# A change to a kernel

A Trainium2 kernel in raw Bass. Each change is traced through the code before it is run; then its result is given, and at the end why.

## The inputs

From the reference program:

~~~python
kernel_name = 'mk_vit_tower_cls_d1_tok_img1024_r4_01a92c'
~~~

The reference program's inputs, by name, type and shape:

~~~text
x: float32 [16, 96, 96, 3]
cls_tok: float32 [1, 1, 256]
L0_tok_W_proj: float32 [256, 768]
L0_tok_b_proj: float32 [256]
L0_tok_pos_emb: float32 [36, 256]
L0_attn_Wq: float32 [256, 256]
L0_attn_Wk: float32 [256, 256]
L0_attn_Wv: float32 [256, 256]
L0_attn_Wo: float32 [256, 256]
L0_attn_bo: float32 [256]
L0_attn_betas: float32 [1, 4, 1, 1]
L0_attn_mem: float32 [4, 64, 64]
L0_attn_z: float32 [4, 64, 1]
L0_ffn_ln_gamma: float32 [256]
L0_ffn_ln_beta: float32 [256]
L0_ffn_router_w: float32 [8, 256]
L0_ffn_w12: float32 [8, 2048, 256]
L0_ffn_w3: float32 [8, 256, 1024]
~~~

## The kernel

This version passes the check below. Parts that the changes do not touch are left out, as marked.

~~~python
from contextlib import ExitStack
import numpy as np
import concourse.bass as bass
from concourse import mybir
F32 = mybir.dt.float32
F32R = mybir.dt.float32r
BF16 = mybir.dt.bfloat16
U32 = mybir.dt.uint32
ALU = mybir.AluOpType
ACT = mybir.ActivationFunctionType
AX_X = mybir.AxisListType.X
P = 128
D = 256
KD = D // P
IMAGES, SIDE, PATCH, CHANNELS = 16, 96, 16, 3
NPATCH = (SIDE // PATCH) ** 2
S = NPATCH + 1
T = IMAGES * S
KE = PATCH * PATCH * CHANNELS // P
IMG_PER_GROUP = P // S
G_ROWS = IMG_PER_GROUP * S
GROUPS = -(-T // G_ROWS)
ROWS = [min(G_ROWS, T - g * G_ROWS) for g in range(GROUPS)]
HEADS, HD = 4, 64
HALF = T // 2
EXPERTS, TOPK = 8, 2
# ... lines 27 to 34 stand in the diff
EPS = 1e-5
# ... lines 36 to 71 stand in the diff
        def sb1(name, shape, dt=F32):
            return dense.enter_context(nc.sbuf_tensor(name, shape, dt))
        pos = sb1("pos", [G_ROWS, D])
        bias = sb1("bias", [G_ROWS, D])
        ident_bf = sb1("ident_bf", [G_ROWS, G_ROWS], BF16)
# ... lines 77 to 83 stand in the diff
        def in_x_space(rows, a, b, c):
            start = x_taken[0]
            x_taken[0] += a * b * c
            return x_flat[0:rows, start:start + a * b * c].rearrange("p (a b c) -> p a b c", a=a, b=b)
# ... lines 88 to 95 stand in the diff
        head_rows = sb1("head_rows", [2 * HEADS, 2, P])
        head_rows_r = sb1("head_rows_r", [2 * HEADS, 2, P], F32R)
        gate = sb1("gate", [G_ROWS, HEADS])
        keep = sb1("keep", [G_ROWS, HEADS])
        h = sb1("h", [G_ROWS, GROUPS, D])
        hn = sb1("hn", [G_ROWS, GROUPS, D])
# ... lines 102 to 117 left out
        den_split = sb1("den_split", [G_ROWS, GROUPS, 2, HEADS], F32R)
        denT = sb1("denT", [2 * HEADS, T], F32R)
        memgate = in_x_space(P, 1, 2, HALF)[:, 0]
        probs = in_x_space(G_ROWS, 2, HEADS, G_ROWS)
        probsT = in_x_space(G_ROWS, 2, HEADS, G_ROWS)
# ... lines 123 to 130 stand in the diff
        mv2 = sb1("mv2", [G_ROWS, GROUPS, 2])
        var1 = sb1("var1", [G_ROWS, GROUPS])
        var2 = sb1("var2", [G_ROWS, GROUPS])
        rstd1 = sb1("rstd1", [G_ROWS, GROUPS])
        rstd2 = sb1("rstd2", [G_ROWS, GROUPS])
# ... lines 136 to 148 stand in the diff
        in_ident = sem("in_ident")
        in_w = sem("in_w")
# ... lines 151 to 161 left out
        in_ffn = sem("in_ffn")
# ... lines 163 to 198 left out
        h2_done = sem("h2_done")
        h2_stored = sem("h2_stored")
# ... lines 201 to 226 stand in the diff
        hid_done = sem("hid_done")
        down_done = sem("down_done")
        yT_done = sem("yT_done")
        y_in_psum = sem("y_in_psum")
        yw_done = [sem(f"yw_done{s}") for s in range(2)]
        scattered = [[sem(f"scattered{b}_{s}") for s in range(2)] for b in range(2)]
        def cols(g):
            return slice(g * G_ROWS, g * G_ROWS + ROWS[g])
        WIDE = [(m, n) for m in range(2) for n in range(2)]
        def half(n):
            return slice(n * HALF, (n + 1) * HALF)
        S_BANK = ((0, 1), (2, 3))
# ... lines 239 to 245 stand in the diff
            for g in range(GROUPS):
                sp.dma_start(x_sb[:, g, :, :], xT[g]).then_inc(in_x[g], 16)
                if g == 0:
                    sp.dma_start(pos[:, :], pos_cls).then_inc(in_pos, 16)
                    sp.dma_start(bias[:, :], bias_rows).then_inc(in_pos, 16)
            sp.dma_start(mask[:, :], c_mask).then_inc(in_attn, 16)
            sp.dma_start(bo_b[:, :], bo.partition_broadcast(G_ROWS)).then_inc(in_attn, 16)
            sp.dma_start(gate[:, :], betas.partition_broadcast(G_ROWS)).then_inc(in_attn, 16)
# ... lines 254 to 274 stand in the diff
                sp.dma_start(w12[e % 3][:, :], w12T[e]).then_inc(w12_in[e % 3], 16)
                sp.wait_ge(down_done, FC * (e - 1))
                sp.dma_start(w3[e % 2][:, :, :], w3T[e]).then_inc(w3_in[e % 2], 16)
            for b in range(2):
                for s in range(2):
                    sp.wait_ge(scattered[b][s], 16 * EXPERTS // 2)
            sp.wait_ge(h2_stored, 16 * GROUPS)
        @block.tensor
        def _(pe):
            E_BANK, T_BANK, V_BANK = (0, 1), (2, 3), (4, 5)
            def embed(g):
# ... lines 286 to 291 left out
                for k in range(KE):
# ... lines 293 to 297 left out
                    mm = pe.matmul(o, x_lo[g % 2][:, k, :], wp_hi[:, k, :], start=False, stop=(k == KE - 1))
                mm.then_inc(embed_done, 1)
            def turn_hn(g):
# ... lines 301 to 306 left out
                for k in range(KD):
                    tr = pe.transpose(bank[T_BANK[g % 2]][:, k * P:k * P + R], hn[0:R, g, k * P:(k + 1) * P], ident[0:R, 0:R])
                tr.then_inc(hnT_in_psum, 1)
            def value(g):
# ... lines 311 to 319 left out
                for k in range(KD):
                    pe.matmul(o, hnT_hi[:, k, full], w_hi[:, 2, k, :], start=(k == 0), stop=False)
                    pe.matmul(o, hnT_hi[:, k, full], w_lo[:, 2, k, :], start=False, stop=False)
                    mm = pe.matmul(o, hnT_lo[:, k, full], w_hi[:, 2, k, :], start=False, stop=(k == KD - 1))
# ... lines 324 to 345 left out
            def memory_den():
                pe.wait_ge(v_done, GROUPS)
                for g in range(GROUPS):
                    R = ROWS[g]
                    for m in range(2):
                        if g == 0 or cols(g - 1).stop <= HALF < cols(g).stop:
                            pe.wait_ge(sq_done, (1 if g == 0 else 2) + 2 * m)
                        mm = pe.matmul(bank[4][0:R, g * HEADS:(g + 1) * HEADS], sqT[:, m, cols(g)], z_sb[:, m, :],
                                       start=(m == 0), stop=(m == 1))
                mm.then_inc(den_in_psum, 1)
            def memory_turn():
                pe.wait_ge(den_done, 1)
                for g in range(GROUPS):
                    R = ROWS[g]
                    b, c = g // (GROUPS // 2), g % (GROUPS // 2) * G_ROWS
                    tr = pe.transpose(bank[4 + b][0:2 * HEADS, c:c + R],
# ... lines 362 to 373 left out
            def score(g):
# ... lines 375 to 380 left out
                for hd in range(HEADS):
                    rows = slice(HD * (hd % 2), HD * (hd % 2) + HD)
                    mm = pe.matmul(bank[S_BANK[g % 2][hd % 2]][0:R, (hd // 2) * R:(hd // 2 + 1) * R], qT[rows, hd // 2, cols(g)],
                                   kT[rows, hd // 2, cols(g)], start=False, stop=True, skip_group_check=True)
                mm.then_inc(s_in_psum, 1)
            def turn_probs(g):
# ... lines 387 to 392 left out
                for hd in range(HEADS):
                    tr = pe.transpose(bank[PT_BANK][0:R, hd * R:(hd + 1) * R], probs[0:R, g % 2, hd, 0:R], ident[0:R, 0:R])
                tr.then_inc(pT_in_psum, 1)
            def attend(g):
# ... lines 397 to 400 left out
                for hd in range(HEADS):
                    rows = slice(HD * (hd % 2), HD * (hd % 2) + HD)
                    mm = pe.matmul(bank[PV_BANK][rows, (hd // 2) * R:(hd // 2 + 1) * R],
                                   v_sb[0:R, g, hd * HD:(hd + 1) * HD], probsT[0:R, g % 2, hd, 0:R], start=True, stop=True)
                mm.then_inc(pv_done, 1)
            def project(g):
# ... lines 407 to 410 left out
                for k in range(2):
                    mm = pe.matmul(bank[WO_BANK][0:R, 0:D], aoT[:, g % 2, k, 0:R], w_sb[:, 3, k, :],
                                   start=(k == 0), stop=(k == 1))
                mm.then_inc(wo_done, 1)
            def turn_xn(g):
# ... lines 416 to 424 stand in the diff
                pe.wait_ge(xnT_done, g + 1)
                for k in range(KD):
# ... lines 427 to 432 stand in the diff
            score(0)
            score(1)
# ... lines 435 to 481 stand in the diff
                for part in range(2):
                    o = bank[GU_BANK[step % len(GU_BANK)]][:, part * NS:(part + 1) * NS]
                    for k in range(KD):
                        mm = pe.matmul(o, w[:, part, k, :], xb[b][:, k, :], start=(k == 0), stop=(k == KD - 1))
                mm.then_inc(gate_up_in_psum, 1)
            def down(e, fc):
# ... lines 488 to 493 left out
                for k in range(KD):
                    mm = pe.matmul(bank[YT_BANK[k]][:, 0:NS], w3[e % 2][:, fc, k * P:(k + 1) * P], hid[:, step % 4, :],
                                   start=(fc == 0), stop=(fc == FC - 1))
                mm.then_inc(down_done, 1)
            def turn_y(e):
                pe.wait_ge(yT_done, KD * (e + 1))
                if e >= 1:
                    pe.wait_ge(yw_done[1], e)
                for s, n in enumerate(TILE_SLOTS):
# ... lines 503 to 516 stand in the diff
                        down(e - 1, FC - 2 + fc)
# ... lines 518 to 525 stand in the diff
        @block.scalar
        def _(act):
            act.dma_start(wp_sb[:, :, :], wpT).then_inc(in_embed, 16)
            act.dma_start(ident[:, :], c_ident).then_inc(in_ident, 16)
# ... lines 530 to 574 left out
            def softmax(t):
# ... lines 576 to 579 left out
                for hd in range(HEADS):
                    a = act.activation(probs[0:R, t % 2, hd, 0:R], bank[S_BANK[t % 2][hd % 2]][0:R, (hd // 2) * R:(hd // 2 + 1) * R], ACT.Exp,
                                       bias=negmax[0:R, t, hd:hd + 1], accum_out=psums[0:R, t, hd:hd + 1])
                a.then_inc(exp_done, 1)
            def copy_probsT(g):
                R = ROWS[g]
                act.wait_ge(pT_in_psum, g + 1)
                if g >= 2:
# ... lines 588 to 604 stand in the diff
            act.activation(denT[:, first:T], bank[5][0:2 * HEADS, 0:T - first], ACT.Copy).then_inc(denT_done, 1)
            softmax(0)
            for n in range(len(WIDE)):
                act.wait_ge(mem_in_psum, n + 1)
                if n >= 2:
# ... lines 610 to 627 stand in the diff
                if step >= 2:
                    act.wait_ge(hid_done, step - 1)
                act.activation(sg[:, step % 2, :], bank[GU_BANK[step % len(GU_BANK)]][:, 0:NS], ACT.Silu).then_inc(silu_done, 1)
            def take_yT(e):
                act.wait_ge(down_done, FC * (e + 1))
                if e >= 1:
                    act.wait_ge(y_in_psum, e)
                for k in range(KD):
# ... lines 636 to 655 stand in the diff
                        outputs(e - 1)
                    if e + 1 < EXPERTS and fc == 6:
# ... lines 658 to 661 left out
        def _(dve):
            steps = [0]
            def then(ins):
                steps[0] += 1
# ... lines 666 to 680 stand in the diff
                dve.tensor_scalar(hn[0:R, g, :], h[0:R, g, :], mv1[0:R, g, 0:1], rstd1[0:R, g:g + 1],
                                  ALU.subtract, ALU.mult).then_inc(hn_done, 1)
            def split_x(g):
                dve.wait_ge(x_hi_done, g + 1)
                dve.tensor_tensor(x_lo[g % 2], x_sb[:, g, :, :], x_hi[g % 2].bitcast(F32), ALU.subtract).then_inc(x_lo_done, 1)
# ... lines 686 to 697 left out
            for g in range(GROUPS):
# ... lines 699 to 706 left out
                dve.tensor_scalar(var1[0:R, g:g + 1], mv1[0:R, g, 1:2], EPS, None, ALU.add).then_inc(var1_done, 1)
# ... lines 708 to 711 left out
                norm1(g)
            split_hnT(GROUPS - 1)
# ... lines 714 to 719 stand in the diff
            then(dve.tensor_scalar(keep[:, :], gate[:, :], -1.0, 1.0, ALU.mult, ALU.add))
            for n, (m, hf) in enumerate(WIDE):
                dve.wait_ge(q_done, n + 1)
                dve.tensor_scalar(qneg[:, m, half(hf)], qT[:, m, half(hf)], 0.0, None, ALU.min).then_inc(qneg_done, 1)
            for n, (m, hf) in enumerate(WIDE):
                dve.wait_ge(qexp_done, n + 1)
                dve.scalar_tensor_tensor(out=sqT[:, m, half(hf)], in0=qT[:, m, half(hf)], scalar=0.0,
                                         in1=qneg[:, m, half(hf)], op0=ALU.max, op1=ALU.add).then_inc(sq_done, 1)
            def row_max(g):
# ... lines 729 to 749 left out
            def normalise(g):
# ... lines 751 to 756 left out
            def add_memory(g):
# ... lines 758 to 765 left out
            def residual(g):
# ... lines 767 to 769 left out
                dve.tensor_tensor(h2[0:R, g, :], bank[WO_BANK][0:R, 0:D], h[0:R, g, :], ALU.add).then_inc(h2_done, 1)
                dve.wait_ge(h2_done, g + 1)
                then(dve.bn_stats(stats[0:R, g, :], h2[0:R, g, :]))
                then(dve.bn_aggr(mv2[0:R, g, :], stats[0:R, g, :]))
# ... lines 774 to 860 stand in the diff
                if step >= 4:
                    dve.wait_ge(down_done, step - 3)
                dve.tensor_tensor(hid[:, step % 4, :], bank[GU_BANK[step % len(GU_BANK)]][:, NS:2 * NS], sg[:, step % 2, :],
                                  ALU.mult).then_inc(hid_done, 1)
# ... lines 865 to 880 stand in the diff
            pool.tensor_tensor(wp_lo[:, KE // 2:KE, :], wp_sb[:, KE // 2:KE, :], wp_hi[:, KE // 2:KE, :].bitcast(F32),
                               ALU.subtract).then_inc(wp_lo_done[1], 1)
            pool.wait_ge(in_pos, 32)
            pool.tensor_tensor(pos[:, :], pos[:, :], bias[:, :], ALU.add).then_inc(pos_done, 1)
            pool.wait_ge(consts_set, 1)
            for g in range(GROUPS):
                R = ROWS[g]
                if g < 3:
                    pool.wait_ge(w_hi_done, g + 1)
                    which = (2, 0, 1)[g]
                    pool.tensor_tensor(w_lo[:, which, :, :], w_sb[:, which, :, :], w_hi[:, which, :, :].bitcast(F32),
                                       ALU.subtract).then_inc(w_lo_done, 1)
# ... lines 893 to 895 left out
            for g in range(GROUPS):
# ... lines 897 to 917 stand in the diff
            for e in range(EXPERTS):
                if e >= 1:
                    for s in range(2):
                        pool.wait_ge(scattered[1 - e % 2][s], 16 * ((e - 1) // 2 + 1))
                for s in range(2):
                    scatter(e, s)
def _constants():
    q = np.arange(G_ROWS)
# ... lines 926 to 938 stand in the diff
    import concourse.bacc as bacc
    from concourse.bass_utils import run_bass_kernel_spmd
    side = SIDE // PATCH
    def to_partitions(a, k):
        return a.reshape(k, P, -1).transpose(1, 0, 2)
# ... lines 944 to 956 left out
    weights = [np.asarray(w).T for w in (L0_attn_Wq, L0_attn_Wk, L0_attn_Wv, L0_attn_Wo)]
    arrays = [
        tokens.transpose(0, 3, 2, 1),
        to_partitions(np.asarray(L0_tok_W_proj).T, KE),
        np.tile(image_rows, (IMG_PER_GROUP, 1)),
# ... lines 962 to 968 stand in the diff
    ] + _constants()
    nc = bacc.Bacc("TRN2", target_bir_lowering=False, num_devices=1)
    inputs, args = {}, []
    for n, a in enumerate(arrays):
        a = np.ascontiguousarray(a)
# ... lines 974 to 979 left out
~~~

## The check

Each version is built for the chip and then run in the instruction-level simulator with its race detector on. The run must end, and the outputs must be finite and agree with the reference within bounds. A version can fail by a data race, a semaphore race, a deadlock, NaN or inf, wrong values, a read of memory that it has not written, or a refusal by the build. The simulator fills memory that was never written with NaN and refuses most reads of bytes that still belong to an earlier tile.

## Change 1, to the kernel above

~~~diff
--- before.py
+++ after.py
@@ -27,8 +27,12 @@
 F = 1024
 FC = F // P
 CAP = -(-T * TOPK * 5 // (4 * EXPERTS))
-NS = CAP + CAP % 2
+NS = CAP
 TILE_SLOTS = (P, NS - P)
+LANES = (P, 48)
+ROW = 288
+TOP_AT, TOPI_AT, TOKEN_AT = D, D + 8, D + 16
+AREA = 640
 SCATTER_ROWS = (P, 64)
 PIECE = 2 * KD * P
 STEPS = EXPERTS * FC
@@ -36,36 +40,34 @@
 FAR = 4096.0
 MASKED = -3.0e38
 def vit_tower(nc, xT, wpT, pos_cls, bias_rows, wqkvoT, bo, betas, mem_diag, z4, gamma, beta, routerT, w12T, w3T,
-              c_mask, c_before, c_ident, c_slots, c_token, c_head, out):
+              c_mask, c_before, c_ident, c_token, c_head, c_expert, c_area, out):
     with ExitStack() as ctx:
         def sb(name, shape, dt=F32):
             return ctx.enter_context(nc.sbuf_tensor(name, shape, dt))
         def sem(name):
             return ctx.enter_context(nc.semaphore(name))
         bank = [ctx.enter_context(nc.psum_tensor(f"bank{i}", [P, 512], F32)) for i in range(8)]
-        slot_iota = sb("slot_iota", [G_ROWS, NS])
+        rows_dram = nc.dram_tensor("token_rows", (EXPERTS * AREA, ROW), F32, kind="Internal").ap()
         expert_iota = sb("expert_iota", [G_ROWS, EXPERTS])
-        token_info = sb("token_info", [G_ROWS, GROUPS])
+        expert_of = sb("expert_of", [P, EXPERTS])
         ident = sb("ident", [P, P])
         h2 = sb("h2", [P, GROUPS, D])
-        xn_hi = sb("xn_hi", [G_ROWS, GROUPS, D], F32R)
-        xn_lo = sb("xn_lo", [G_ROWS, GROUPS, D], F32R)
+        rowbuf = sb("rowbuf", [G_ROWS + 1, GROUPS, ROW])
+        rows_in = sb("rows_in", [P, EXPERTS, 2, ROW])
         logits = sb("logits", [G_ROWS, GROUPS, EXPERTS])
-        top = sb("top", [G_ROWS, GROUPS, 8])
-        top_i = sb("top_i", [G_ROWS, GROUPS, 8], U32)
-        top_f = sb("top_f", [G_ROWS, GROUPS, 8])
-        hot0 = sb("hot0", [G_ROWS, GROUPS, EXPERTS])
-        hot1 = sb("hot1", [G_ROWS, GROUPS, EXPERTS])
-        hot = sb("hot", [G_ROWS, GROUPS, EXPERTS])
-        place = sb("place", [G_ROWS, EXPERTS, GROUPS])
-        gap = sb("gap", [G_ROWS, GROUPS])
-        e1 = sb("e1", [G_ROWS, GROUPS])
-        unused = sb("unused", [G_ROWS, GROUPS])
-        p0 = sb("p0", [G_ROWS, GROUPS])
-        p1 = sb("p1", [G_ROWS, GROUPS])
-        wt = sb("wt", [G_ROWS, EXPERTS, GROUPS])
-        wt1 = sb("wt1", [G_ROWS, EXPERTS, GROUPS])
-        info = sb("info", [G_ROWS, EXPERTS, GROUPS, 4], F32R)
+        hots = sb("hots", [G_ROWS, 2, EXPERTS])
+        hot = sb("hot", [G_ROWS, GROUPS, EXPERTS], BF16)
+        placed = sb("placed", [G_ROWS, 2, EXPERTS])
+        dest = sb("dest", [G_ROWS + 1, GROUPS, 2], U32)
+        before_bf = sb("before_bf", [G_ROWS, G_ROWS], BF16)
+        ones_bf = sb("ones_bf", [G_ROWS, G_ROWS], BF16)
+        area_bf = sb("area_bf", [1, EXPERTS], BF16)
+        gamma_t = sb("gamma_t", [P, KD])
+        beta_t = sb("beta_t", [P, KD])
+        chosen = sb("chosen", [P, 2, EXPERTS, 2])
+        gap = sb("gap", [P, EXPERTS, 2])
+        e1 = sb("e1", [P, EXPERTS, 2])
+        unused = sb("unused", [1, 8])
         w12 = [sb(f"w12_{b}", [P, FC * PIECE]) for b in range(2)]
         w3 = [sb(f"w3_{b}", [P, FC, D]) for b in range(2)]
         dense = ExitStack()
@@ -77,7 +79,6 @@
         mask_bf = sb1("mask_bf", [G_ROWS, G_ROWS], BF16)
         mask = sb1("mask", [G_ROWS, G_ROWS])
         before = sb1("before", [G_ROWS, G_ROWS])
-        ones = sb1("ones", [G_ROWS, G_ROWS])
         x_flat = sb1("x_flat", [P, GROUPS * KE * G_ROWS])
         x_sb = x_flat[:, :].rearrange("p (g k c) -> p g k c", g=GROUPS, k=KE)
         x_taken = [0]
@@ -88,8 +89,8 @@
         wp_sb = sb1("wp_sb", [P, KE, D])
         w_sb = sb1("w_sb", [P, 4, KD, D])
         bo_b = sb1("bo_b", [G_ROWS, D])
-        gamma_b = sb1("gamma_b", [G_ROWS, D])
-        beta_b = sb1("beta_b", [G_ROWS, D])
+        area_row = sb1("area_row", [1, EXPERTS])
+        token_info = sb1("token_info", [G_ROWS, GROUPS])
         router_sb = sb1("router_sb", [P, KD, EXPERTS])
         mem_bd = sb1("mem_bd", [P, 2, P])
         z_sb = sb1("z_sb", [P, 2, HEADS])
@@ -123,8 +124,6 @@
         negmax = sb1("negmax", [G_ROWS, GROUPS, HEADS])
         psums = sb1("psums", [G_ROWS, GROUPS, HEADS])
         aoT = in_x_space(P, 2, 2, G_ROWS)
-        xg = hn
-        xn = hn
         xnT = sb1("xnT", [P, 2, KD, G_ROWS])
         stats = sb1("stats", [G_ROWS, GROUPS, 6])
         mv1 = sb1("mv1", [G_ROWS, GROUPS, 2])
@@ -136,13 +135,12 @@
         minus_half = sb1("minus_half", [G_ROWS, 1])
         dense.close()
         w12.append(sb("w12_2", [P, FC * PIECE]))
-        pick = sb("pick", [G_ROWS, GROUPS, NS], F32R)
         xb = [sb(f"xb{b}", [P, KD, NS]) for b in range(2)]
         sg = sb("sg", [P, 2, NS])
         hid = sb("hid", [P, 4, NS])
         yT = sb("yT", [P, KD, NS])
-        w_slot = [sb(f"w_slot{b}", [P, 2]) for b in range(2)]
-        slot_token = [sb(f"slot_token{b}", [P, 2], U32) for b in range(2)]
+        w_slot = sb("w_slot", [P, EXPERTS, 2])
+        slot_token = sb("slot_token", [P, EXPERTS, 2], U32)
         yw = [[sb(f"yw{b}_{s}", [P, D]) for s in range(2)] for b in range(2)]
         in_embed = sem("in_embed")
         in_x = [sem(f"in_x{g}") for g in range(GROUPS)]
@@ -201,26 +199,25 @@
         var2_done = sem("var2_done")
         rstd2_done = sem("rstd2_done")
         xn_done = sem("xn_done")
-        xn_hi_done = sem("xn_hi_done")
-        xn_lo_done = sem("xn_lo_done")
         xnT_in_psum = sem("xnT_in_psum")
         xnT_done = sem("xnT_done")
         logits_in_psum = sem("logits_in_psum")
         logits_read = sem("logits_read")
         hot_done = sem("hot_done")
         count_done = sem("count_done")
-        place_done = sem("place_done")
+        dest_done = sem("dest_done")
+        rows_cleared = sem("rows_cleared")
+        area_cleared = sem("area_cleared")
+        rows_sent = sem("rows_sent")
+        rows_back = [sem(f"rows_back{e}") for e in range(EXPERTS)]
         gap_done = sem("gap_done")
         e1_done = sem("e1_done")
-        info_done = sem("info_done")
         dve_step = sem("dve_step")
         slots_cleared = sem("slots_cleared")
         w12_in = [sem(f"w12_in{b}") for b in range(3)]
         w3_in = [sem(f"w3_in{b}") for b in range(2)]
-        pick_done = sem("pick_done")
-        gather_done = sem("gather_done")
+        xT_in_psum = sem("xT_in_psum")
         xb_done = sem("xb_done")
-        slots_in_psum = sem("slots_in_psum")
         slots_done = sem("slots_done")
         gate_up_in_psum = sem("gate_up_in_psum")
         silu_done = sem("silu_done")
@@ -239,7 +236,6 @@
         PT_BANK = 4
         PV_BANK, WO_BANK = 5, 6
         ROUTER_BANK = 7
-        PLACE_BANK = 3
         block = ctx.enter_context(nc.Block())
         @block.sync
         def _(sp):
@@ -254,21 +250,30 @@
             sp.dma_start(z_sb[:, :, :], z4).then_inc(in_attn, 16)
             sp.dma_start(mem_bd[:, :, :], mem_diag).then_inc(in_attn, 16)
             sp.dma_start(head_rows[:, :, :], c_head).then_inc(in_attn, 16)
+            sp.dma_start(gamma_t[:, :], gamma).then_inc(in_ffn, 16)
+            sp.dma_start(beta_t[:, :], beta).then_inc(in_ffn, 16)
+            sp.dma_start(router_sb[:, :, :], routerT).then_inc(in_ffn, 16)
+            sp.dma_start(before[:, :], c_before).then_inc(in_ffn, 16)
+            sp.dma_start(expert_iota[:, :], c_expert.partition_broadcast(G_ROWS)).then_inc(in_ffn, 16)
+            sp.dma_start(expert_of[:, :], c_expert.partition_broadcast(P)).then_inc(in_ffn, 16)
+            sp.dma_start(area_row[:, :], c_area).then_inc(in_ffn, 16)
+            sp.dma_start(token_info[:, :], c_token).then_inc(in_ffn, 16)
+            sp.wait_ge(rows_cleared, 1)
+            clear_rows = 12
+            sp.dma_start(rows_dram.rearrange("(e r) w -> e (r w)", e=EXPERTS)[:, 0:P // EXPERTS * clear_rows * ROW]
+                         .rearrange("e (q c) -> e q c", q=P // EXPERTS),
+                         rows_in[:, 0:clear_rows // 2, :, :].rearrange("p a s w -> p (a s w)")).then_inc(area_cleared, 16)
             for b in range(2):
                 sp.dma_start(w12[b][:, :], w12T[b]).then_inc(w12_in[b], 16)
                 sp.dma_start(w3[b][:, :, :], w3T[b]).then_inc(w3_in[b], 16)
-                if b == 0:
-                    sp.dma_start(gamma_b[:, :], gamma.partition_broadcast(G_ROWS)).then_inc(in_ffn, 16)
-                    sp.dma_start(beta_b[:, :], beta.partition_broadcast(G_ROWS)).then_inc(in_ffn, 16)
-                    sp.dma_start(router_sb[:, :, :], routerT).then_inc(in_ffn, 16)
-                    sp.dma_start(before[:, :], c_before).then_inc(in_ffn, 16)
-                    sp.dma_start(slot_iota[:, :], c_slots.partition_broadcast(G_ROWS)).then_inc(in_ffn, 16)
-                    sp.dma_start(expert_iota[:, :], c_slots[0:EXPERTS].partition_broadcast(G_ROWS)).then_inc(in_ffn, 16)
-                    sp.dma_start(token_info[:, :], c_token).then_inc(in_ffn, 16)
             for g in range(GROUPS):
                 sp.wait_ge(h2_done, g + 1)
                 sp.dma_start(out[g * G_ROWS:g * G_ROWS + ROWS[g], :], h2[0:ROWS[g], g, :]).then_inc(h2_stored, 16)
-            sp.wait_ge(place_done, 1)
+            sp.wait_ge(rows_sent, 16 * 2 * GROUPS)
+            for e in range(EXPERTS):
+                for lo, hi in ((0, P), (P, P + LANES[1]), (P + LANES[1], NS)):
+                    s, at = lo // P, lo % P
+                    sp.dma_start(rows_in[at:at + hi - lo, e, s, :], rows_dram[e * AREA + lo:e * AREA + hi, :]).then_inc(rows_back[e], 16)
             for e in range(2, EXPERTS):
                 if e >= 3:
                     sp.wait_ge(gate_up_in_psum, FC * (e - 2))
@@ -416,9 +421,9 @@
                 R = ROWS[g]
                 pe.wait_ge(xn_done, g + 1)
                 if g >= 1:
-                    pe.wait_ge(logits_read, g)
+                    pe.wait_ge(dest_done, g)
                 for k in range(KD):
-                    tr = pe.transpose(bank[ROUTER_BANK][:, k * P:k * P + R], xn[0:R, g, k * P:(k + 1) * P], ident[0:R, 0:R])
+                    tr = pe.transpose(bank[ROUTER_BANK][:, k * P:k * P + R], rowbuf[0:R, g, k * P:(k + 1) * P], ident[0:R, 0:R])
                 tr.then_inc(xnT_in_psum, 1)
             def route(g):
                 R = ROWS[g]
@@ -427,6 +432,15 @@
                     mm = pe.matmul(bank[ROUTER_BANK][0:R, 2 * P:2 * P + EXPERTS], xnT[:, g % 2, k, 0:R],
                                    router_sb[:, k, :], start=(k == 0), stop=(k == KD - 1))
                 mm.then_inc(logits_in_psum, 1)
+            def count(g):
+                R = ROWS[g]
+                o = bank[ROUTER_BANK][0:R, 2 * P + EXPERTS:2 * P + 2 * EXPERTS]
+                pe.wait_ge(logits_read, g + 1)
+                pe.matmul(o, ones_bf[0:1, 0:R], area_bf[:, :], start=True, stop=False)
+                for past in range(g):
+                    pe.matmul(o, ones_bf[:, 0:R], hot[:, past, :], start=False, stop=False)
+                pe.wait_ge(hot_done, g + 1)
+                pe.matmul(o, before_bf[0:R, 0:R], hot[0:R, g, :], start=False, stop=True).then_inc(count_done, 1)
             memory_den()
             pe.wait_ge(k_done, 4)
             pe.wait_ge(mask_set, 1)
@@ -435,47 +449,24 @@
             memory_turn()
             memory()
             for t in range(GROUPS + 7):
-                for lag, stage in ((6, route), (3, turn_probs), (4, project), (5, turn_xn), (0, score), (3, attend)):
+                for lag, stage in ((6, route), (3, turn_probs), (4, project), (6, count), (5, turn_xn), (0, score), (3, attend)):
                     if 0 <= t - lag < GROUPS and not (stage == score and t - lag < 2):
                         stage(t - lag)
-            pe.wait_ge(hot_done, 1)
-            for g in range(GROUPS - 1):
-                later = GROUPS - 1 - g
-                pe.matmul(bank[PLACE_BANK][0:G_ROWS, (g + 1) * EXPERTS:GROUPS * EXPERTS].rearrange("p (g e) -> p g e", e=EXPERTS),
-                          ones[:, :], hot[:, g:g + 1, :].broadcast_to([G_ROWS, later, EXPERTS]),
-                          start=(g == 0), stop=False, skip_group_check=True)
-            pe.wait_ge(hot_done, 2)
-            mm = pe.matmul(bank[PLACE_BANK][0:G_ROWS, 0:GROUPS * EXPERTS], before[:, :],
-                           hot[:, :, :].rearrange("p g e -> p (g e)"), start=False, stop=True, skip_group_check=True)
-            mm.then_inc(count_done, 1)
             GU_BANK, YT_BANK, XB_BANK, Y_BANK = (0, 1, 2, 7), (3, 4), 5, 6
-            def gather(e):
+            def turn_x(e):
+                pe.wait_ge(rows_back[e], 48)
                 if e >= 1:
-                    pe.wait_ge(slots_done, e)
+                    pe.wait_ge(xb_done, KD * e)
                 for k in range(KD):
-                    for part, x in enumerate((xn_hi, xn_lo)):
-                        for g in range(GROUPS):
-                            if k == 0 and part == 0 and g % (GROUPS // 2) == 0:
-                                pe.wait_ge(pick_done, 2 * e + 1 + g // (GROUPS // 2))
-                            R = ROWS[g]
-                            mm = pe.matmul(bank[XB_BANK][:, k * NS:(k + 1) * NS], x[0:R, g, k * P:(k + 1) * P], pick[0:R, g, :],
-                                           start=(part == 0 and g == 0), stop=(part == 1 and g == GROUPS - 1))
-                mm.then_inc(gather_done, 1)
-            def slot_info(e):
-                if e == 0:
-                    pe.wait_ge(info_done, 1)
-                    pe.wait_ge(xb_done, 1)
-                for s, n in enumerate(TILE_SLOTS):
-                    for g in range(GROUPS):
-                        R = ROWS[g]
-                        mm = pe.matmul(bank[XB_BANK][0:n, 2 * NS + 4 * s:2 * NS + 4 * s + 4], pick[0:R, g, s * P:s * P + n],
-                                       info[0:R, e, g, :], start=(g == 0), stop=(g == GROUPS - 1))
-                mm.then_inc(slots_in_psum, 1)
+                    for s, n in enumerate(TILE_SLOTS):
+                        tr = pe.transpose(bank[XB_BANK][:, k * D + s * P:k * D + s * P + n], rows_in[0:n, e, s, k * P:(k + 1) * P],
+                                          ident[0:n, 0:n])
+                tr.then_inc(xT_in_psum, 1)
             def gate_up(e, fc):
                 step, b = FC * e + fc, e % 2
                 if fc == 0:
                     pe.wait_ge(w12_in[e % 3], 16 * (e // 3) + 16)
-                    pe.wait_ge(xb_done, e + 1)
+                    pe.wait_ge(xb_done, KD * (e + 1))
                 if step >= len(GU_BANK):
                     pe.wait_ge(hid_done, step - len(GU_BANK) + 1)
                 w = w12[e % 3][:, fc * PIECE:(fc + 1) * PIECE].rearrange("p (n k f) -> p n k f", n=2, k=KD)
@@ -503,14 +494,10 @@
                     for k in range(KD):
                         tr = pe.transpose(bank[Y_BANK][0:n, s * D + k * P:s * D + (k + 1) * P], yT[:, k, s * P:s * P + n], ident[:, :])
                 tr.then_inc(y_in_psum, 1)
-            pe.wait_ge(xn_hi_done, GROUPS)
-            pe.wait_ge(xn_lo_done, GROUPS)
-            gather(0)
+            turn_x(0)
             for e in range(EXPERTS):
                 for fc in range(FC):
                     gate_up(e, fc)
-                    if e == 0 and fc == 0:
-                        slot_info(0)
                     if fc >= 2:
                         down(e, fc - 2)
                     elif e >= 1:
@@ -518,8 +505,7 @@
                     if e >= 1 and fc == 2:
                         turn_y(e - 1)
                     if fc == 5 and e + 1 < EXPERTS:
-                        gather(e + 1)
-                        slot_info(e + 1)
+                        turn_x(e + 1)
             down(EXPERTS - 1, FC - 2)
             down(EXPERTS - 1, FC - 1)
             turn_y(EXPERTS - 1)
@@ -588,17 +574,17 @@
                     act.wait_ge(pv_done, g - 1)
                 act.activation(probsT[0:R, g % 2, :, 0:R], bank[PT_BANK][0:R, 0:HEADS * R].rearrange("p (h c) -> p h c", h=HEADS),
                                ACT.Copy).then_inc(pT_done, 1)
-            def split_xn(g):
-                R = ROWS[g]
-                act.wait_ge(xn_done, g + 1)
-                act.activation(xn_hi[0:R, g, :], xn[0:R, g, :], ACT.Copy).then_inc(xn_hi_done, 1)
             def copy_xnT(g):
                 R = ROWS[g]
                 act.wait_ge(xnT_in_psum, g + 1)
                 if g >= 2:
                     act.wait_ge(logits_in_psum, g - 1)
-                act.activation(xnT[:, g % 2, :, 0:R], bank[ROUTER_BANK][:, 0:2 * P].rearrange("p (k c) -> p k c", k=KD)[:, :, 0:R],
-                               ACT.Copy).then_inc(xnT_done, 1)
+                if g == 0:
+                    act.wait_ge(in_ffn, 128)
+                for k in range(KD):
+                    a = act.activation(xnT[:, g % 2, k, 0:R], bank[ROUTER_BANK][:, k * P:k * P + R], ACT.Identity,
+                                       scale=gamma_t[:, k:k + 1], bias=beta_t[:, k:k + 1])
+                a.then_inc(xnT_done, 1)
             act.wait_ge(denT_in_psum, 1)
             first = GROUPS // 2 * G_ROWS
             act.activation(denT[:, 0:first], bank[4][0:2 * HEADS, 0:first], ACT.Copy).then_inc(denT_done, 1)
@@ -610,18 +596,18 @@
                     act.wait_ge(mem_done, n - 1)
                 act.activation(memgate[:, n % 2, :], bank[4 + n % 2][:, 0:HALF], ACT.Copy).then_inc(memgate_done, 1)
             for t in range(GROUPS + 7):
-                for lag, stage in ((6, split_xn), (1, softmax), (5, copy_xnT), (2, copy_probsT)):
+                for lag, stage in ((1, softmax), (5, copy_xnT), (2, copy_probsT)):
                     if 0 <= t - lag < GROUPS and not (stage == softmax and t - lag < 1):
                         stage(t - lag)
-            act.wait_ge(gap_done, 1)
-            act.activation(e1[:, :], gap[:, :], ACT.Exp).then_inc(e1_done, 1)
             GU_BANK, YT_BANK, XB_BANK, Y_BANK = (0, 1, 2, 7), (3, 4), 5, 6
             def take_tokens(e):
-                act.wait_ge(gather_done, e + 1)
-                if e >= 1:
-                    act.wait_ge(slots_in_psum, e + 1)
-                act.activation(xb[e % 2][:, :, :], bank[XB_BANK][:, 0:KD * NS].rearrange("p (k c) -> p k c", k=KD),
-                               ACT.Copy).then_inc(xb_done, 1)
+                act.wait_ge(xT_in_psum, e + 1)
+                for k in range(KD):
+                    act.activation(xb[e % 2][:, k, :], bank[XB_BANK][:, k * D:k * D + NS], ACT.Identity,
+                                   scale=gamma_t[:, k:k + 1], bias=beta_t[:, k:k + 1]).then_inc(xb_done, 1)
+            def weigh():
+                act.wait_ge(gap_done, 1)
+                act.activation(e1[:, :, :], gap[:, :, :], ACT.Exp).then_inc(e1_done, 1)
             def silu(e, fc):
                 step = FC * e + fc
                 act.wait_ge(gate_up_in_psum, step + 1)
@@ -636,20 +622,22 @@
                     act.activation(yT[:, k, :], bank[YT_BANK[k]][:, 0:NS], ACT.Copy).then_inc(yT_done, 1)
             def outputs(e):
                 b = e % 2
-                act.wait_ge(slots_done, e + 1)
                 act.wait_ge(y_in_psum, e + 1)
                 for s, n in enumerate(TILE_SLOTS):
                     if e == 0:
                         act.wait_ge(slots_cleared, 1)
+                        act.wait_ge(slots_done, 1)
                     if e >= 2:
                         act.wait_ge(scattered[b][s], 16 * (e // 2))
                     act.activation(yw[b][s][0:n, :], bank[Y_BANK][0:n, s * D:(s + 1) * D], ACT.Copy,
-                                   scale=w_slot[b][0:n, s:s + 1]).then_inc(yw_done[s], 1)
-            act.activation(unused[:, :], gap[:, :], ACT.Silu)
+                                   scale=w_slot[0:n, e, s:s + 1]).then_inc(yw_done[s], 1)
+            act.activation(unused[:, :], area_row[:, :], ACT.Silu)
             take_tokens(0)
             for e in range(EXPERTS):
                 for fc in range(FC):
                     silu(e, fc)
+                    if e == 0 and fc == 4:
+                        weigh()
                     if e >= 1 and fc == 1:
                         take_yT(e - 1)
                     if e >= 1 and fc == 3:
@@ -666,15 +654,15 @@
                 ins.then_inc(dve_step, 1)
                 dve.wait_ge(dve_step, steps[0])
             dve.memset(minus_half[:, :], -0.5).then_inc(consts_set, 1)
-            dve.memset(ones[:, :], 1.0)
+            dve.memset(ones_bf[:, :], 1.0)
+            dve.memset(dest[:, :, :], EXPERTS * AREA)
+            then(dve.memset(rowbuf[:, :, :], 0.0))
+            dve.memset(rows_in[:, :, :, :], 0.0).then_inc(rows_cleared, 1)
             dve.wait_ge(in_ident, 16)
             dve.tensor_copy(ident_bf[:, :], ident[0:G_ROWS, 0:G_ROWS])
             dve.memset(logits[:, :, :], 0.0)
-            dve.memset(top[:, :, :], 0.0)
-            dve.memset(top_i[:, :, :], 0)
             dve.memset(den[:, :, :], 1.0)
             dve.memset(hot[:, :, :], 0.0)
-            then(dve.memset(info[:, :, :, :].bitcast(F32), 0.0))
             def norm1(g):
                 R = ROWS[g]
                 dve.wait_ge(rstd1_done, g + 1)
@@ -714,6 +702,10 @@
             dve.wait_ge(in_attn, 96)
             dve.tensor_copy(head_rows_r[:, :, :], head_rows[:, :, :])
             dve.tensor_copy(mask_bf[:, :], mask[:, :]).then_inc(mask_set, 1)
+            dve.wait_ge(in_ffn, 128)
+            dve.tensor_copy(rowbuf[0:G_ROWS, :, TOKEN_AT], token_info[:, :])
+            dve.tensor_copy(before_bf[:, :], before[:, :])
+            dve.tensor_copy(area_bf[:, :], area_row[:, :])
             dve.wait_ge(gate_exp, 1)
             then(dve.tensor_scalar(gate[:, :], gate[:, :], 1.0, None, ALU.add))
             then(dve.reciprocal(gate[:, :], gate[:, :]))
@@ -774,87 +766,57 @@
                 dve.tensor_scalar(var2[0:R, g:g + 1], mv2[0:R, g, 1:2], 1.0 + EPS, EPS * EPS, ALU.mult, ALU.add).then_inc(var2_done, 1)
             def norm2(g):
                 R = ROWS[g]
-                if g == 0:
-                    dve.wait_ge(in_ffn, 112)
-                then(dve.scalar_tensor_tensor(out=xg[0:R, g, :], in0=h2[0:R, g, :], scalar=mv2[0:R, g, 0:1],
-                                              in1=gamma_b[0:R, :], op0=ALU.subtract, op1=ALU.mult))
                 dve.wait_ge(rstd2_done, g + 1)
-                dve.scalar_tensor_tensor(out=xn[0:R, g, :], in0=xg[0:R, g, :], scalar=rstd2[0:R, g:g + 1],
-                                         in1=beta_b[0:R, :], op0=ALU.mult, op1=ALU.add).then_inc(xn_done, 1)
+                dve.tensor_scalar(rowbuf[0:R, g, 0:D], h2[0:R, g, :], mv2[0:R, g, 0:1], rstd2[0:R, g:g + 1],
+                                  ALU.subtract, ALU.mult).then_inc(xn_done, 1)
             def rank(g):
                 R = ROWS[g]
                 dve.wait_ge(logits_in_psum, g + 1)
                 dve.tensor_scalar(logits[0:R, g, :], bank[ROUTER_BANK][0:R, 2 * P:2 * P + EXPERTS], 1e4, -1e4,
                                   ALU.min, ALU.max).then_inc(logits_read, 1)
                 dve.wait_ge(logits_read, g + 1)
-                then(dve.max(top[0:R, g, :], logits[0:R, g, :]))
-                then(dve.max_index(top_i[0:R, g, :], top[0:R, g, :], logits[0:R, g, :]))
-            def choices(g0, g1):
-                R, gs = ROWS[g0], slice(g0, g1)
-                then(dve.tensor_copy(top_f[:, gs, :], top_i[:, gs, :]))
-                hots = expert_iota[:, :].unsqueeze(1).broadcast_to([G_ROWS, g1 - g0, EXPERTS])
-                dve.tensor_tensor(hot0[:, gs, :], hots, top_f[:, gs, 0:1].broadcast_to([G_ROWS, g1 - g0, EXPERTS]), ALU.is_equal)
-                then(dve.tensor_tensor(hot1[:, gs, :], hots, top_f[:, gs, 1:2].broadcast_to([G_ROWS, g1 - g0, EXPERTS]), ALU.is_equal))
-                dve.tensor_tensor(hot[0:R, gs, :], hot0[0:R, gs, :], hot1[0:R, gs, :], ALU.add).then_inc(hot_done, 1)
-            GU_BANK, XB_BANK = (0, 1, 2, 7), 5
-            def choose(e, part):
-                if e >= 1:
-                    dve.wait_ge(gather_done, e)
-                    dve.wait_ge(slots_in_psum, e)
-                gs = slice(part * (GROUPS // 2), (part + 1) * (GROUPS // 2))
-                dve.tensor_tensor(pick[:, gs, :], slot_iota[:, :].unsqueeze(1).broadcast_to([G_ROWS, GROUPS // 2, NS]),
-                                  place[:, e, gs].unsqueeze(2).broadcast_to([G_ROWS, GROUPS // 2, NS]), ALU.is_equal).then_inc(pick_done, 1)
+                top = rowbuf[0:R, g, TOP_AT:TOP_AT + 8]
+                top_i = rowbuf[0:R, g, TOPI_AT:TOPI_AT + 8].bitcast(U32)
+                then(dve.max(top, logits[0:R, g, :]))
+                then(dve.max_index(top_i, top, logits[0:R, g, :]))
+                then(dve.tensor_tensor(hots[0:R, :, :], expert_iota[0:R, :].unsqueeze(1).broadcast_to([R, 2, EXPERTS]),
+                                       top_i[:, 0:2].unsqueeze(2).broadcast_to([R, 2, EXPERTS]), ALU.is_equal))
+                dve.tensor_tensor(hot[0:R, g, :], hots[0:R, 0, :], hots[0:R, 1, :], ALU.add).then_inc(hot_done, 1)
+            def send(g):
+                R = ROWS[g]
+                dve.wait_ge(count_done, g + 1)
+                then(dve.tensor_tensor(placed[0:R, :, :], hots[0:R, :, :],
+                                       bank[ROUTER_BANK][0:R, 2 * P + EXPERTS:2 * P + 2 * EXPERTS].unsqueeze(1).broadcast_to([R, 2, EXPERTS]), ALU.mult))
+                dve.tensor_reduce(dest[0:R, g, :], placed[0:R, :, :], AX_X, ALU.add).then_inc(dest_done, 1)
+            GU_BANK = (0, 1, 2, 7)
             memory_den()
             row_max(0)
             row_max(1)
             for n, (m, hf) in enumerate(WIDE):
                 memory_part(n, m, hf)
             for t in range(GROUPS + 7):
-                for lag, stage in ((5, residual), (4, add_memory), (1, row_max), (6, rank), (5, norm2), (2, normalise)):
+                for lag, stage in ((5, residual), (4, add_memory), (1, row_max), (6, rank), (5, norm2), (6, send), (2, normalise)):
                     if 0 <= t - lag < GROUPS and not (stage == row_max and t - lag < 2):
                         stage(t - lag)
-                if t == GROUPS + 4:
-                    choices(0, GROUPS - 1)
-            choices(GROUPS - 1, GROUPS)
-            dve.wait_ge(count_done, 1)
-            place_gp = place[:, :, :].rearrange("p e g -> p g e")
-            then(dve.scalar_tensor_tensor(out=place_gp, in0=bank[PLACE_BANK][0:G_ROWS, 0:GROUPS * EXPERTS].rearrange("p (g e) -> p g e", e=EXPERTS),
-                                          scalar=1.0, in1=hot[:, :, :], op0=ALU.add, op1=ALU.mult))
-            dve.tensor_scalar(place[:, :, :], place[:, :, :], -1.0, None, ALU.add).then_inc(place_done, 1)
-            dve.wait_ge(place_done, 1)
-            dve.wait_ge(xn_lo_done, GROUPS)
-            choose(0, 0)
-            choose(0, 1)
-            dve.tensor_tensor(gap[:, :], top[:, :, 1], top[:, :, 0], ALU.subtract).then_inc(gap_done, 1)
-            dve.wait_ge(e1_done, 1)
-            then(dve.tensor_scalar(p0[:, :], e1[:, :], 1.0, 1e-12, ALU.add, ALU.add))
-            then(dve.reciprocal(p0[:, :], p0[:, :]))
-            then(dve.tensor_tensor(p1[:, :], p0[:, :], e1[:, :], ALU.mult))
-            wt_gp = wt[:, :, :].rearrange("p e g -> p g e")
-            wt1_gp = wt1[:, :, :].rearrange("p e g -> p g e")
-            dve.tensor_tensor(wt_gp, hot0[:, :, :], p0[:, :].unsqueeze(2).broadcast_to([G_ROWS, GROUPS, EXPERTS]), ALU.mult)
-            then(dve.tensor_tensor(wt1_gp, hot1[:, :, :], p1[:, :].unsqueeze(2).broadcast_to([G_ROWS, GROUPS, EXPERTS]), ALU.mult))
-            then(dve.tensor_tensor(wt[:, :, :], wt[:, :, :], wt1[:, :, :], ALU.add))
-            dve.tensor_copy(info[:, :, :, 0], token_info[:, :].unsqueeze(1).broadcast_to([G_ROWS, EXPERTS, GROUPS]))
-            then(dve.tensor_copy(info[:, :, :, 1], wt[:, :, :]))
-            dve.tensor_tensor(info[:, :, :, 2], wt[:, :, :], info[:, :, :, 1].bitcast(F32), ALU.subtract).then_inc(info_done, 1)
             for b in range(2):
                 for s in range(2):
                     clear_ins = dve.memset(yw[b][s][:, :], 0.0)
-                then(dve.memset(slot_token[b][:, :], int(FAR)))
             clear_ins.then_inc(slots_cleared, 1)
-            def slots(e):
-                b = e % 2
-                dve.wait_ge(slots_in_psum, e + 1)
-                dve.wait_ge(xb_done, e + 1)
-                if e >= 2:
-                    for s in range(2):
-                        dve.wait_ge(scattered[b][s], 16 * (e // 2))
-                for s, n in enumerate(TILE_SLOTS):
-                    raw = bank[XB_BANK][0:n, 2 * NS + 4 * s:2 * NS + 4 * s + 4]
-                    dve.tensor_reduce(w_slot[b][0:n, s:s + 1], raw[:, 1:3], AX_X, ALU.add)
-                    last = dve.tensor_scalar(slot_token[b][0:n, s:s + 1], raw[:, 0:1], FAR, None, ALU.add)
-                last.then_inc(slots_done, 1)
+            def slots_before():
+                for e in range(EXPERTS):
+                    dve.wait_ge(rows_back[e], 48)
+                for k in range(2):
+                    dve.tensor_tensor(chosen[:, k, :, :], rows_in[:, :, :, TOPI_AT + k].bitcast(U32),
+                                      expert_of[:, :].unsqueeze(2).broadcast_to([P, EXPERTS, 2]), ALU.is_equal)
+                dve.tensor_scalar(slot_token[:, :, :], rows_in[:, :, :, TOKEN_AT], FAR, None, ALU.add)
+                dve.tensor_tensor(gap[:, :, :], rows_in[:, :, :, TOP_AT + 1], rows_in[:, :, :, TOP_AT], ALU.subtract).then_inc(gap_done, 1)
+            def slots_after():
+                dve.wait_ge(e1_done, 1)
+                then(dve.tensor_tensor(chosen[:, 1, :, :], chosen[:, 1, :, :], e1[:, :, :], ALU.mult))
+                dve.tensor_scalar(e1[:, :, :], e1[:, :, :], 1.0, 1e-12, ALU.add, ALU.add)
+                then(dve.tensor_tensor(w_slot[:, :, :], chosen[:, 0, :, :], chosen[:, 1, :, :], ALU.add))
+                then(dve.reciprocal(e1[:, :, :], e1[:, :, :]))
+                dve.tensor_tensor(w_slot[:, :, :], w_slot[:, :, :], e1[:, :, :], ALU.mult).then_inc(slots_done, 1)
             def hidden(e, fc):
                 step = FC * e + fc
                 dve.wait_ge(silu_done, step + 1)
@@ -865,16 +827,10 @@
             for e in range(EXPERTS):
                 for fc in range(FC):
                     hidden(e, fc)
-                    if e == 0 and fc == 0:
-                        slots(0)
-                    if e + 1 < EXPERTS:
-                        if e == 0 and fc in (1, 2):
-                            choose(1, fc - 1)
-                        if fc == 6:
-                            slots(e + 1)
-                        if e + 2 < EXPERTS and fc == 7:
-                            choose(e + 2, 0)
-                            choose(e + 2, 1)
+                    if e == 0 and fc == 3:
+                        slots_before()
+                    if e == 0 and fc == 5:
+                        slots_after()
         @block.gpsimd
         def _(pool):
             pool.wait_ge(wp_hi_done, 2)
@@ -897,21 +853,28 @@
                 R = ROWS[g]
                 pool.wait_ge(hn_done, g + 1)
                 pool.tensor_tensor(h[0:R, g, :], h[0:R, g, :], bo_b[0:R, :], ALU.add).then_inc(h_bo_done, 1)
-            def split_xn(g):
-                R = ROWS[g]
-                pool.wait_ge(xn_hi_done, g + 1)
-                pool.tensor_tensor(xn_lo[0:R, g, :], xn[0:R, g, :], xn_hi[0:R, g, :].bitcast(F32), ALU.subtract).then_inc(xn_lo_done, 1)
+            def send(g):
+                n = -(-ROWS[g] // 16) * 16
+                pool.wait_ge(dest_done, g + 1)
+                if g == 0:
+                    pool.wait_ge(area_cleared, 16)
+                for k in range(TOPK):
+                    pool.indirect_dma_start(out=rows_dram, out_offset=bass.IndirectOffsetOnAxis(ap=dest[0:n, g, k:k + 1], axis=0),
+                                            in_=rowbuf[0:n, g, :], in_offset=None, bounds_check=EXPERTS * AREA - 1,
+                                            oob_is_err=False).then_inc(rows_sent, 16)
             for t in range(GROUPS + 1):
                 if t < GROUPS:
                     R = ROWS[t]
                     pool.wait_ge(var2_done, t + 1)
                     pool.tensor_tensor(rstd2[0:R, t:t + 1], var2[0:R, t:t + 1], minus_half[0:R, :], ALU.pow).then_inc(rstd2_done, 1)
                 if t >= 1:
-                    split_xn(t - 1)
+                    send(t - 1)
             def scatter(e, s):
                 b, n = e % 2, SCATTER_ROWS[s]
                 pool.wait_ge(yw_done[s], e + 1)
-                pool.indirect_dma_start(out=out, out_offset=bass.IndirectOffsetOnAxis(ap=slot_token[b][0:n, s:s + 1], axis=0),
+                if e == 0:
+                    pool.wait_ge(slots_done, 1)
+                pool.indirect_dma_start(out=out, out_offset=bass.IndirectOffsetOnAxis(ap=slot_token[0:n, e, s:s + 1], axis=0),
                                         in_=yw[b][s][0:n, :], in_offset=None, bounds_check=T - 1, oob_is_err=False,
                                         compute_op=ALU.add).then_inc(scattered[b][s], 16)
             pool.wait_ge(h2_stored, 16 * GROUPS)
@@ -926,13 +889,12 @@
     seen = (q[:, None] // S == q[None, :] // S) & (q[:, None] >= q[None, :])
     mask = np.where(seen, 0, MASKED).astype(np.float32)
     before = (q[:, None] < q[None, :]).astype(np.float32)
-    slots = np.arange(NS, dtype=np.float32)
-    slots[CAP:] = -2 - np.arange(NS - CAP)
+    expert = np.arange(EXPERTS, dtype=np.float32)
     token = (np.minimum(q[:, None] + G_ROWS * np.arange(GROUPS)[None, :], T) - FAR).astype(np.float32)
     head = np.zeros((2, HEADS, 2, P), np.float32)
     for n in range(HEADS):
         head[:, n, n // 2, n % 2 * HD:(n % 2 + 1) * HD] = 1
-    return [mask, before, np.eye(P, dtype=np.float32), slots, token, head.reshape(2 * HEADS, 2, P)]
+    return [mask, before, np.eye(P, dtype=np.float32), token, head.reshape(2 * HEADS, 2, P), expert, AREA * expert[None, :]]
 def kernel(x, cls_tok, L0_tok_W_proj, L0_tok_b_proj, L0_tok_pos_emb, L0_attn_Wq, L0_attn_Wk, L0_attn_Wv, L0_attn_Wo,
            L0_attn_bo, L0_attn_betas, L0_attn_mem, L0_attn_z, L0_ffn_ln_gamma, L0_ffn_ln_beta, L0_ffn_router_w,
            L0_ffn_w12, L0_ffn_w3):
@@ -962,7 +924,7 @@
         np.tile(bias_rows, (IMG_PER_GROUP, 1)),
         np.stack([to_partitions(w, KD) for w in weights], axis=1),
         np.asarray(L0_attn_bo), np.asarray(L0_attn_betas).reshape(HEADS), mem_diag, z4,
-        np.asarray(L0_ffn_ln_gamma), np.asarray(L0_ffn_ln_beta),
+        np.asarray(L0_ffn_ln_gamma).reshape(KD, P).T, np.asarray(L0_ffn_ln_beta).reshape(KD, P).T,
         to_partitions(np.asarray(L0_ffn_router_w).T, KD),
         np.asarray(L0_ffn_w12).reshape(EXPERTS, 2, FC, P, KD, P).transpose(0, 5, 2, 1, 4, 3).reshape(EXPERTS, P, -1),
         np.asarray(L0_ffn_w3).transpose(0, 2, 1).reshape(EXPERTS, FC, P, D).transpose(0, 2, 1, 3),
~~~

### Trace

1. The diff, hunk by hunk.
- Constants: `NS = CAP`, `LANES`, `ROW`, column offsets, `AREA`.
- Buffers: DRAM `token_rows`; new `rowbuf`, `rows_in`, `dest`, `hots`, `placed`, bf16 tables; `xn_hi/lo`, `pick`, `info` go. `gamma_t/beta_t` replace row forms; `area_row`, `token_info` become dense; `w_slot/slot_token` cover all experts.
- Semaphores: `dest_done`, `rows_cleared`, `area_cleared`, `rows_sent`, `rows_back[e]`, `xT_in_psum`.
- SP: `in_ffn` loads, area clear, rows read back.
- PE: `count(g)` in bank 7, `turn_x` in bank 5.
- ACT: affine copies, `weigh`.
- DVE: `rank`, `send`, `slots_before/after`.
- Pool: indirect `send`; `scatter` offsets.
- Host: argument order and `gamma` layout.

2. Constants. S=37, T=592, G_ROWS=111, GROUPS=6, ROWS=111 five times then 37. CAP=5920/32=185, TILE_SLOTS=(128,57). Gate and up take 2·185=370 columns of one bank. `turn_x` ends at 256+128+57=441 of 512. Both fit. The odd NS meets plain F32 operands, since F32R `pick` is gone.

3. Is every `in_ffn` wait met? Eight loads give 128, and both DVE and ACT wait for 128. `router_sb` is read by PE after `xnT_done`, which ACT raises after that wait. The host list ends token, head, expert, area, matching `c_token, c_head, c_expert, c_area`; `gamma` as `.reshape(KD, P).T` is [128,2], matching `gamma_t`.

4. Area clear. The destination is, per expert, 16·12·288 elements, viewed as [8,16,3456]; the source is `rows_in[:, 0:6]`, [128,3456]. Counts agree, and 192 rows cover the 185 that are read. The ranks differ; both sides enumerate in the same order, and the printed lines show no rule against it. `rows_cleared` orders the memset before it; Pool waits `area_cleared` before its first send.

5. Are destinations right? For g=0 the K=1 matmul adds 640·e; 4480=35·128 is exact in bf16. `before_bf` adds earlier tokens in the group; `ones_bf` adds whole earlier groups. Only groups 0 to 4 are ever `past`, all with 111 rows. A count is at most 591, inside 640, so areas cannot collide. `tensor_reduce` over eight entries leaves the one chosen, exact in fp32, converted to U32. Its U32 output is a 32-bit one. DVE takes one PSUM input in `placed`, as the Trainium skill's PSUM page allows.

6. Padding rows. n is 112 for full groups and 48 for the last. Row 111, and rows 37 to 47 of g=5, keep `dest` 5120 from the memset, above bound 5119, so they are skipped. `rowbuf` row 111 was cleared by `then(dve.memset(rowbuf[:, :, :], 0.0))`. Nothing unwritten is sent.

7. Bank 7. `route(g)` writes columns 256 to 263, DVE reads them and raises `logits_read`, then `count(g)` starts at 264. Its start clears written-bits for the bank, but, as the PSUM page states, not data, and no other accumulation is open there. `turn_xn(g+1)` waits `dest_done >= g+1`, after `placed` has read the counts. ACT's transposed read is already behind `xnT_done`. No engines collide.

8. Could the new waits cycle? At t=6, DVE runs residual(1), add_memory(2), row_max(5), rank(0), norm2(1), send(0), normalise(4). PE runs route(0), turn_probs(3), project(2), count(0), turn_xn(1), attend(3). rank(0) meets route(0); count(0) meets rank(0); send(0) meets count(0); turn_xn(1) meets send(0) and norm2(1). project(2) needs add_memory(2), issued before rank. Pool's `rstd2` for 1 precedes its send(0), and for 2 needs send(0) and the `var2_done` of residual(2), both before norm2(2) at t=7. The last trip, t=11, has rank(5), count(5), send(5) alone. It drains.

9. Read-back. Twelve sends of 16 total 192, the value SP awaits. For each expert the pieces land at partitions 0–127, then 0–47 and 48–56 of s=1; 3·16=48 matches both waits. `rows_in` elsewhere is zero from the memset. Empty slots carry token 0, so `slot_token` is 4096, out of bounds; their activations become beta, finite. Real tokens carry id−4096, restored exactly. Indices stored as U32 bits travel only by DMA and DVE bitcast; PE transposes columns 0 to 255 only.

10. Removed dense lifetimes. From the dense base: two 1024-byte rows, two bf16 and two F32 tables reach about 3384; `x_flat` to about 19368; `wp_sb` to 25512; `w_sb` to 33704; `bo_b` to 34728, then `area_row`. The reused area holds `w12_2` 16384, two `xb` 2960, `sg` 1480, `hid` 2960, `yT` 1480, two 64-byte tables and 4096 of `yw`, ending near 29488. Thus the late `act.activation(unused[:, :], area_row[:, :], ACT.Silu)` reads untouched bytes. `w12[2]` loads after `rows_sent`, hence after count(5), project(5) and attend(5).

11. Late stages. `slots_before` follows hidden(0,3); `weigh` follows silu(0,4); `slots_after` follows hidden(0,5). silu(0,4) does not need `gap_done`; silu(0,5) follows weigh, and hidden(0,5) then runs, so no cycle. Weights (c0+c1·e1)/(1+e1) match the earlier p0, p1. `e1` is incremented before the `then` on `w_slot`, so the reciprocal follows a later instruction's completion on the FIFO engine. Pool waits `slots_done`, ACT too, before reading the tables.

12. `xb[e%2]` reuse: `turn_x(e+1)` sits after gate_up(e,5), hence after gate_up(e-1,7), the last reader of that buffer. The bank waits `xb_done >= KD·e`. `gate_up` needs KD·(e+1), both halves.

13. Space. `rows_in` adds 18432 bytes and `rowbuf` 6912; `xn_hi/lo` free 12288, `gamma_b/beta_b` 2048, and small tables about 3 KiB. Net growth is some 8 KiB at the dense peak. Lines 102 to 117 are left out, so no total can be formed.

14. The riskiest new access is Pool's indirect send into reused DRAM rows; `area_cleared`, `dest_done` and `rows_sent` order it, and the 5119 bound drops padding. Residual doubts are space and the clear DMA's differing view. The forecast is a pass.

Verdict before the run: it passes the check (chance of passing: 73 in 100).

### Result

The version was refused by the build.

~~~text
ValueError: Not accumulating in float32! This might be a precision bug. Fix or silence `with nc.allow_low_precision(reason=...):`
  line 939, in kernel: vit_tower(nc, *args)
  line 649, in vit_tower: @block.vector
  line 800, in _: stage(t - lag)
  line 790, in send: dve.tensor_reduce(dest[0:R, g, :], placed[0:R, :, :], AX_X, ALU.add).then_inc(dest_done, 1)
~~~

## Trying a fix

The refusal comes while the Vector block is traced. Line 790, in `send`, calls `dve.tensor_reduce(dest[0:R, g, :], placed[0:R, :, :], AX_X, ALU.add)`; line 800 is the stage call, line 649 the block and line 939 the kernel call. Change 1 declares `dest` as U32, because the indirect DMA reads row numbers from it, and makes this add reduction write there directly. The build demands a float32 result from an accumulating reduction, even though one nonzero entry per row stays exact. Step 5 looked only at exactness and the 32-bit width. A repair must reduce into F32 and convert afterwards, with a completed step between the two and `dest_done` on the conversion. Making `dest` itself F32 would spoil the DMA's indices. No other printed reduction has an integer output; `slot_token` is written by a non-reducing `tensor_scalar`.

~~~diff
--- before.py
+++ after.py
@@ -60,4 +60,5 @@
         placed = sb("placed", [G_ROWS, 2, EXPERTS])
         dest = sb("dest", [G_ROWS + 1, GROUPS, 2], U32)
+        dest_f = sb("dest_f", [G_ROWS, GROUPS, 2])
         before_bf = sb("before_bf", [G_ROWS, G_ROWS], BF16)
         ones_bf = sb("ones_bf", [G_ROWS, G_ROWS], BF16)
@@ -788,5 +789,6 @@
                 then(dve.tensor_tensor(placed[0:R, :, :], hots[0:R, :, :],
                                        bank[ROUTER_BANK][0:R, 2 * P + EXPERTS:2 * P + 2 * EXPERTS].unsqueeze(1).broadcast_to([R, 2, EXPERTS]), ALU.mult))
-                dve.tensor_reduce(dest[0:R, g, :], placed[0:R, :, :], AX_X, ALU.add).then_inc(dest_done, 1)
+                then(dve.tensor_reduce(dest_f[0:R, g, :], placed[0:R, :, :], AX_X, ALU.add))
+                dve.tensor_copy(dest[0:R, g, :], dest_f[0:R, g, :]).then_inc(dest_done, 1)
             GU_BANK = (0, 1, 2, 7)
             memory_den()
~~~

The reduction now ends in F32, and `then` completes it before the copy writes U32. Values stay below 5120, so the conversion is exact, and `dest_done` still counts once per group. `dest_f` has its own columns per group and costs 48 bytes per partition, a small risk to an unknown total. The Pool block had not been traced when the build stopped, so its indirect sends, the area clear and the strided bitcast reads may still hide a fault. Chance of passing: 70 in 100.

The patched version passed the check.

The pass confirms that an F32 sum followed by a conversion is accepted, and that the Pool block, clear DMA and bitcast reads built and met the check; the patched version was not run on a chip. The patch cures the fault for the check and keeps the row exchange. It gives up 48 bytes per partition and adds one copy and one wait per group. No run tested whether `dest_f` needs separate columns per group. The try says that a repair must reduce into F32, which is too strong: the message also offers `with nc.allow_low_precision(reason=...):`. It also lists the area clear among the parts not yet traced, but the area clear stands in the SP block, above the Vector block; what the refusal left untested there was the rest of its build and its run, not its tracing.

## Why change 1 failed

The rule is the builder's own: it refused this accumulating reduction because its output is not float32, whatever values it sums, and its message names `nc.allow_low_precision` as the way to silence that. Before the change, the printed lines summed into `w_slot`, which was F32, and row positions stayed in the F32 tile `place`. The objection concerns the declared output and not the arithmetic: the Trainium skill's page on the Vector engine says that it computes in FP32 internally, and a destination is at most 4480 + 591 = 5071, far below 2^24.

On a chip. The build refuses this version, so no program exists and nothing reaches a chip.

The trace in hindsight. Step 5 met the deciding line and closed it on the value and the element width. It assumed without checking that a reduce with `ALU.add` may write any 32-bit dtype. A refusal by the build was a named way to fail the check, yet step 14 left only space and the clear DMA as doubts.

Step 11 holds on the reuse of `e1`: the addition into `w_slot`, with its wait, stands between the rewrite of `e1` and the reciprocal, and the patched version keeps those lines.

Step 8 misstates the end of the loop: `range(GROUPS + 7)` runs to t=12, where no stage is left, and at t=11 the PE also runs `route(5)`. Its finding that no cycle forms is unaffected.

To carry over. When a change adds a `tensor_reduce` with `ALU.add`, check the declared dtype of its output against the builder's float32 accumulation check, separately from whether the value is exact. The U32 output `dest` was refused here; reducing into an F32 tile and converting with `tensor_copy` passed. The message also names an explicit override, `nc.allow_low_precision`.
